# Pair-interaction kernel: bias loads moved to the sync queue, weight splits one group ahead, first-row turning at each block's start

A Trainium2 kernel in raw Bass, reviewed for correctness before it was run.

## The reference

~~~python
import numpy as np
import jax
import jax.numpy as jnp
def _softmax(x, axis=-1):
    return jax.nn.softmax(x, axis=axis)
def _gelu(x):
    return jax.nn.gelu(x, approximate=True)
def _silu(x):
    return jax.nn.silu(x)
def _sigmoid(x):
    return jax.nn.sigmoid(x)
def _layernorm(x, axis=-1, eps=1e-05):
    m = jnp.mean(x, axis=axis, keepdims=True)
    v = jnp.var(x, axis=axis, keepdims=True)
    return (x - m) / jnp.sqrt(v + eps)
def _scatter_add(tgt, idx, src, axis=0):
    return tgt.at[idx].add(src)
def _segment_sum(src, seg, n):
    return jax.ops.segment_sum(src, seg, n)
kernel_name = 'mk_rec_standalone_d1_rec_r8_7e6605'
def setup_inputs(seed: int=0):
    np.random.seed(seed)
    _w = jnp.asarray
    def _rec_inputs():
        import jax
        import jax.numpy as jnp
        _rk = jax.random.key(seed)
        r_emb_inputs = 7.22013e-05 + 1.00017 * jax.random.normal(jax.random.fold_in(_rk, 1), (2048, 16, 256), jnp.float32)
        return r_emb_inputs
    r_emb_inputs = _rec_inputs()
    def _L0_rec_setup():
        import jax, jax.numpy as jnp
        import numpy as np
        NUM_FIELDS = 16
        EMBED = 256
        BATCH = 256
        NUM_PAIRS = NUM_FIELDS * (NUM_FIELDS - 1) // 2
        key = jax.random.key(seed)
        k1, k2, k3 = jax.random.split(key, 3)
        emb_inputs = jax.random.normal(k1, (BATCH, NUM_FIELDS, EMBED), dtype=jnp.float32)
        bound = 1.0 / np.sqrt(NUM_PAIRS)
        weight = jax.random.uniform(k2, (NUM_PAIRS, EMBED, EMBED), dtype=jnp.float32, minval=-bound, maxval=bound)
        bias = jax.random.uniform(k3, (NUM_PAIRS, EMBED), dtype=jnp.float32, minval=-bound, maxval=bound)
        return {'emb_inputs': emb_inputs, 'weight': weight, 'bias': bias}
    _L0_rec_all = _L0_rec_setup()
    _L0_rec_in = {k: v for k, v in _L0_rec_all.items() if k in ('weight', 'bias')}
    del _L0_rec_all
    return {'r_emb_inputs': r_emb_inputs, 'L0_rec_weight': _L0_rec_in['weight'], 'L0_rec_bias': _L0_rec_in['bias']}
def reference(r_emb_inputs, L0_rec_weight, L0_rec_bias):
    import jax
    import jax.numpy as jnp
    def _L0_rec_ref(emb_inputs, weight, bias):
        import jax, jax.numpy as jnp
        import numpy as np
        NUM_FIELDS = 16
        EMBED = 256
        BATCH = 256
        NUM_PAIRS = NUM_FIELDS * (NUM_FIELDS - 1) // 2
        row_idx, col_idx = np.triu_indices(NUM_FIELDS, k=1)
        p = emb_inputs[:, row_idx]
        q = emb_inputs[:, col_idx]
        out = jnp.einsum('bpe,pef->bpf', p, weight) * q + bias
        return out
    y = _L0_rec_ref(r_emb_inputs, L0_rec_weight, L0_rec_bias)
    return y
_drawn_inputs = setup_inputs
def setup_inputs(seed=0):
    import zlib
    import numpy as np
    out = dict(_drawn_inputs(seed))
    spreads = {}
    factors = {}
    for name, (base, spread) in spreads.items():
        noise = np.random.default_rng([zlib.crc32(name.encode()), seed]).standard_normal(out[name].shape)
        drawn = base * np.exp(spread * noise) if base else spread * noise
        out[name] = jnp.asarray(drawn.astype(out[name].dtype))
    for name, factor in factors.items():
        out[name] = (out[name] * factor).astype(out[name].dtype)
    return out
~~~

## The kernel before

This version passed the check below.

~~~python
from contextlib import ExitStack, contextmanager
from typing import NamedTuple
import concourse.bass as bass
from concourse import mybir
F32 = mybir.dt.float32
F32R = mybir.dt.float32r
ALU = mybir.AluOpType
P = 128
FIELDS = 16
EMBED = 256
BATCH = 2048
PAIRS = FIELDS * (FIELDS - 1) // 2
BLOCKS = 2
TILES = BATCH // P // BLOCKS
STEP_TILES = 2
STEPS = TILES // STEP_TILES
CHUNKS = EMBED // P
HI, LO = 0, 1
ROWS = FIELDS - 1
EVEN_GROUPS = (FIELDS - 2) // 2
LAST_K = EVEN_GROUPS
BLOCK_GROUPS = (LAST_K + 1) ** 2
class Group(NamedTuple):
    seq: object
    before: object
    pair: object
    j: object
    width: int
    parity: int
    row: object
    next_i: object
    turns: object
    last: bool
    ahead: bool
class Walk:
    def __init__(self, eng):
        self.eng = eng
        self.seq = eng.alloc_register("groups_so_far")
        self.before = eng.alloc_register("group_before")
        self.pair = eng.alloc_register("pairs_so_far")
        eng.reg_mov(self.seq, 0)
        eng.reg_mov(self.before, 0)
    def bounded(self, value, high):
        return self.eng.bass.s_assert_within(value, 0, high, skip_runtime_bounds_check_because="the loops' ranges bound it")
    def start_block(self):
        self.eng.reg_mov(self.pair, 0)
    def one(self, group, blk, k, i, g, width, first=False, last=False):
        seq = self.eng.snap(self.bounded(self.eng.snap(self.seq), BLOCKS * BLOCK_GROUPS - 1))
        pair = self.eng.snap(self.bounded(self.eng.snap(self.pair), PAIRS - width))
        j = FIELDS - 1 if width == 1 else self.bounded(2 * k + i + 1 + 2 * g, FIELDS - width)
        before = self.eng.snap(self.before)
        ahead = not last and not (isinstance(k, int) and k == LAST_K - 1 and i == 1)
        group(Group(seq, before, pair, j, width, i, ROWS * blk + 2 * k + i, 0 if last else 2 * k + i + 1,
                    0 if last else 1 - i if first else None, last, ahead))
        self.eng.reg_mov(self.before, self.seq)
        self.eng.reg_add(self.seq, self.seq, 1)
        self.eng.reg_add(self.pair, self.pair, width)
    def row_pair(self, blk, k, group):
        if isinstance(k, int) and k == LAST_K:
            self.one(group, blk, k, 0, None, 1, last=True)
            return
        for i in range(2):
            self.one(group, blk, k, i, 0, 2, first=True)
            if not (isinstance(k, int) and k == LAST_K - 1):
                with self.eng.Fori(1, EVEN_GROUPS - k) as g:
                    self.one(group, blk, k, i, g, 2)
            if i == 0:
                self.one(group, blk, k, i, None, 1)
    def block(self, blk, group):
        with self.eng.Fori(0, LAST_K - 1) as k:
            self.row_pair(blk, k, group)
        self.row_pair(blk, LAST_K - 1, group)
        self.row_pair(blk, LAST_K, group)
def interaction_kernel(nc: bass.Bass, x: bass.AP, weight: bass.AP, bias: bass.AP, out: bass.AP):
    assert x.shape == (BATCH, FIELDS, EMBED) and weight.shape == (PAIRS, EMBED, EMBED)
    assert bias.shape == (PAIRS, EMBED) and out.shape == (BATCH, PAIRS, EMBED)
    with ExitStack() as ctx:
        def sbuf(name, shape, dtype):
            return ctx.enter_context(nc.sbuf_tensor(name, shape, dtype))
        def sem(name):
            return ctx.enter_context(nc.semaphore(name))
        rows = sbuf("rows", [P, TILES, FIELDS * EMBED], F32)
        turned = sbuf("turned", [P, 2, TILES, 2, CHUNKS, P], F32R)
        unturned = sbuf("unturned", [P, STEP_TILES, EMBED], F32)
        w_raw = sbuf("w_raw", [P, 2, 2, CHUNKS, EMBED], F32)
        w_split = sbuf("w_split", [P, 2, 2, 2, CHUNKS, EMBED], F32R)
        bias_all = sbuf("bias_all", [P, 2, 2 * EMBED], F32)
        staged = sbuf("staged", [P, STEPS, STEP_TILES, 2 * EMBED], F32)
        begun = sbuf("begun", [P, 4 + STEPS, 2], F32)
        identity = sbuf("identity", [P, P], F32)
        slots = ctx.enter_context(nc.psum_tensor("slots", [P, STEPS, STEP_TILES, 2 * EMBED], F32))
        identity_zero = sem("identity_zero")
        identity_ready = sem("identity_ready")
        x_landed = sem("x_landed")
        w_landed = sem("w_landed")
        bias_landed = sem("bias_landed")
        w_hi_ready = sem("w_hi_ready")
        unturned_ready = sem("unturned_ready")
        turned_psum = sem("turned_psum")
        turned_hi = sem("turned_hi")
        turned_lo = sem("turned_lo")
        matmul_done = sem("matmul_done")
        slot_drained = sem("slot_drained")
        w_lo_ready = sem("w_lo_ready")
        bias_added = sem("bias_added")
        stored = [sem(f"stored_{s}") for s in range(STEPS)]
        x_cols = x.rearrange("(t p) n f -> p t (n f)", p=P)
        out_cols = out.rearrange("(t p) n f -> p t (n f)", p=P)
        w_rows = weight.rearrange("n (p c) f -> p n (c f)", c=CHUNKS)
        def step_tiles(s):
            return slice(STEP_TILES * s, STEP_TILES * (s + 1))
        def turning_slot(s):
            return (s + 2) % STEPS
        block = ctx.enter_context(nc.Block())
        @block.sync
        def _(sp):
            def load_fields(blk, m):
                if not (isinstance(m, int) and blk == 0 and m == 0):
                    sp.wait_ge(x_landed, 16 * (FIELDS // 2 * blk + m))
                sp.dma_start(rows[:, :, bass.ds(2 * EMBED * m, 2 * EMBED)],
                             x_cols[:, blk * TILES:(blk + 1) * TILES, bass.ds(2 * EMBED * m, 2 * EMBED)]
                             ).then_inc(x_landed, 16)
            earlier_w_loads = sp.alloc_register("earlier_w_loads")
            def load_group(g, start=False):
                if not start:
                    sp.reg_mov(earlier_w_loads, 16 * g.seq)
                    sp.wait_ge(w_lo_ready, 1 + g.before)
                    sp.wait_ge(w_landed, earlier_w_loads)
                sp.dma_start(w_raw[:, bass.ds(g.seq % 2, 1), 0:g.width].rearrange("p o n c f -> p (o n) (c f)"),
                             w_rows[:, bass.ds(g.pair, g.width), :]).then_inc(w_landed, 16)
                if start:
                    load_fields(0, 0)
            def first_row_group(g):
                start = g.turns == 1
                load_group(g, start)
                if g.parity == 0 and g.width == 2:
                    load_fields(0, 1 if start else walk.bounded((g.j + 1) // 2, FIELDS // 2 - 1))
            def row_pair_of_block_0(k):
                def load(g):
                    load_group(g)
                    if g.turns == 0:
                        sp.wait_ge(slot_drained, STEPS * g.before)
                        load_fields(1, k - 1)
                walk.row_pair(0, k, load)
            def next_block_group(g):
                load_group(g)
                if g.turns == 1:
                    sp.wait_ge(slot_drained, STEPS + STEPS * BLOCK_GROUPS)
                    load_fields(1, LAST_K - 1)
                    load_fields(1, LAST_K)
            walk = Walk(sp)
            walk.start_block()
            walk.row_pair(0, 0, first_row_group)
            with sp.Fori(1, LAST_K - 1) as k:
                row_pair_of_block_0(k)
            row_pair_of_block_0(LAST_K - 1)
            walk.row_pair(0, LAST_K, load_group)
            walk.start_block()
            walk.row_pair(1, 0, next_block_group)
            with sp.Fori(1, LAST_K - 1) as k:
                walk.row_pair(1, k, load_group)
            walk.row_pair(1, LAST_K - 1, load_group)
            walk.row_pair(1, LAST_K, load_group)
        @block.tensor
        def _(pe):
            def turn(row, s):
                pe.wait_ge(unturned_ready, STEPS * row + s + 1)
                for t in range(STEP_TILES):
                    for c in range(CHUNKS):
                        at = P * (CHUNKS * t + c)
                        mm = pe.transpose(slots[:, turning_slot(s), 0, at:at + P],
                                          unturned[:, t, c::CHUNKS], identity[:, :])
                mm.then_inc(turned_psum, 1)
            def group(g):
                cols = g.width * EMBED
                pe.wait_ge(w_hi_ready, g.seq + 1)
                pe.wait_ge(w_lo_ready, 1 + g.seq + 1)
                weights = w_split[:, bass.ds(g.seq % 2, 1)]
                for s in range(STEPS):
                    pe.wait_ge(slot_drained, STEPS * g.seq + s + 1)
                    turnings = STEPS * (g.row if g.turns is not None else g.row + 1)
                    turnings = turnings + turning_slot(s) + 1 if s < 2 else None
                    if g.turns is not None and s >= 2:
                        turnings = STEPS * (g.row + 1) + s - 1
                    if turnings is not None:
                        pe.wait_ge(turned_hi, turnings)
                        pe.wait_ge(turned_lo, turnings)
                    for t in range(STEP_TILES):
                        sums = slots[:, s, t, 0:cols]
                        for c in range(CHUNKS):
                            for part, parts in ((HI, (HI, LO)), (LO, (HI,))):
                                p = turned[:, g.parity, STEP_TILES * s + t, part, c, :]
                                for w in parts:
                                    mm = pe.matmul(sums, p,
                                                   weights[:, :, w, 0:g.width, c, :].rearrange("p o n f -> p (o n) f"),
                                                   start=(c == 0 and part == HI and w == HI),
                                                   stop=(c == CHUNKS - 1 and part == LO))
                    mm.then_inc(matmul_done, 1)
                    if g.turns is not None:
                        pe.wait_ge(slot_drained, STEPS * g.seq + s + 3)
                        turn(g.row + 1, s)
            pe.wait_ge(identity_ready, 1)
            walk = Walk(pe)
            pe.wait_ge(slot_drained, STEPS)
            for s in range(STEPS):
                turn(0, s)
            with pe.Fori(0, BLOCKS) as blk:
                walk.start_block()
                walk.block(blk, group)
        @block.scalar
        def _(act):
            def split_turned(row, s, parity):
                act.wait_ge(turned_psum, STEPS * row + s + 1)
                nc.scalar.copy(turned[:, parity, step_tiles(s), HI].rearrange("p t c b -> p t (c b)"),
                               slots[:, turning_slot(s), 0, :].rearrange("p (t e) -> p t e", t=STEP_TILES)
                               ).then_inc(turned_hi, 1)
            def split_weights(seq, done):
                act.wait_ge(w_landed, 16 * (seq + 1))
                act.wait_ge(matmul_done, done)
                nc.scalar.copy(w_split[:, bass.ds(seq % 2, 1), HI].rearrange("p o n c f -> p (o n c f)"),
                               w_raw[:, bass.ds(seq % 2, 1)].rearrange("p o n c f -> p (o n c f)")
                               ).then_inc(w_hi_ready, 1)
            def load_biases(seq, pair, width):
                act.dma_start(bias_all[:, bass.ds(seq % 2, 1), 0:width * EMBED],
                              bias[bass.ds(pair, width), :].rearrange("n f -> (n f)").unsqueeze(0)
                              .partition_broadcast(P)).then_inc(bias_landed, 16)
            def store(blk, g, s):
                act.wait_ge(bias_added, STEPS + STEPS * g.seq + s + 1)
                act.dma_start(out_cols[:, bass.ds(blk * TILES + STEP_TILES * s, STEP_TILES),
                                       bass.ds(g.pair * EMBED, g.width * EMBED)],
                              staged[:, s, :, 0:g.width * EMBED]).then_inc(stored[s], 16)
            for s in range(STEPS):
                split_turned(0, s, 0)
            walk = Walk(act)
            with act.Fori(0, BLOCKS) as blk:
                walk.start_block()
                def group(g):
                    if not g.last:
                        width = 2 if g.ahead else 1
                        act.wait_ge(bias_landed, 16 * (g.seq + 1))
                        load_biases(g.seq + 1, walk.bounded(g.pair + g.width, PAIRS - width), width)
                    if g.turns is not None:
                        split_turned(g.row + 1, 0, g.turns)
                    for s in range(STEPS):
                        if g.turns is not None and s < STEPS - 1:
                            split_turned(g.row + 1, s + 1, g.turns)
                        if s == STEPS - 2 and g.ahead:
                            split_weights(g.seq + 2, STEPS + STEPS * g.seq + STEPS)
                        store(blk, g, s)
                load_biases(BLOCK_GROUPS * blk, 0, 2)
                for n in range(2):
                    split_weights(BLOCK_GROUPS * blk + n, STEPS + STEPS * BLOCK_GROUPS * blk)
                walk.block(blk, group)
            for s in range(STEPS):
                act.wait_ge(stored[s], 16 + 16 * BLOCKS * BLOCK_GROUPS)
        @block.vector
        def _(dve):
            def fetch(i, s):
                nc.vector.tensor_copy(unturned[:], rows[:, step_tiles(s), bass.ds(i * EMBED, EMBED)]
                                      ).then_inc(unturned_ready, 1)
            def split_turned(row, s, parity):
                dve.wait_ge(turned_hi, STEPS * row + s + 1)
                high = turned[:, parity, step_tiles(s), HI].rearrange("p t c b -> p t (c b)")
                nc.vector.tensor_tensor(turned[:, parity, step_tiles(s), LO].rearrange("p t c b -> p t (c b)"),
                                        slots[:, turning_slot(s), 0, :].rearrange("p (t e) -> p t e", t=STEP_TILES),
                                        high.bitcast(F32), ALU.subtract).then_inc(turned_lo, 1)
            def split_weights(seq):
                dve.wait_ge(w_hi_ready, seq + 1)
                half = w_split[:, bass.ds(seq % 2, 1)]
                nc.vector.tensor_tensor(half[:, :, LO].rearrange("p o n c f -> p (o n c f)"),
                                        w_raw[:, bass.ds(seq % 2, 1)].rearrange("p o n c f -> p (o n c f)"),
                                        half[:, :, HI].rearrange("p o n c f -> p (o n c f)").bitcast(F32),
                                        ALU.subtract).then_inc(w_lo_ready, 1)
            counts = [(slot_drained, STEPS), (matmul_done, STEPS), (bias_added, STEPS), (w_lo_ready, 1)]
            for n, (count, value) in enumerate(counts + [(x, 16) for x in stored]):
                nc.vector.memset(begun[:, n], 0.0).then_inc(count, value)
            dve.wait_ge(x_landed, 16)
            for s in range(STEPS):
                fetch(0, s)
                split_turned(0, s, 0)
            walk = Walk(dve)
            with dve.Fori(0, BLOCKS) as blk:
                walk.start_block()
                def group(g):
                    cols = g.width * EMBED
                    if g.last:
                        dve.wait_ge(x_landed, 16 * (FIELDS // 2 + 1))
                    if g.turns is not None:
                        fetch(g.next_i, 0)
                    dve.wait_ge(x_landed, 16 * (FIELDS // 2 * blk + (g.j + g.width - 1) // 2 + 1))
                    for s in range(STEPS):
                        dve.wait_ge(matmul_done, STEPS + STEPS * g.seq + s + 1)
                        dve.wait_ge(stored[s], 16 + 16 * g.seq)
                        nc.vector.tensor_tensor(staged[:, s, :, 0:cols], slots[:, s, :, 0:cols],
                                                rows[:, step_tiles(s), bass.ds(g.j * EMBED, cols)],
                                                ALU.mult).then_inc(slot_drained, 1)
                        if g.turns is not None:
                            split_turned(g.row + 1, s, g.turns)
                            if s + 1 < STEPS:
                                fetch(g.next_i, s + 1)
                    if g.ahead:
                        split_weights(g.seq + 2)
                for n in range(2):
                    split_weights(BLOCK_GROUPS * blk + n)
                walk.block(blk, group)
        @block.gpsimd
        def _(pool):
            nc.gpsimd.memset(identity[:], 0.0).then_inc(identity_zero, 1)
            pool.wait_ge(identity_zero, 1)
            nc.gpsimd.affine_select(out=identity[:], in_=identity[:], compare_op=ALU.not_equal, fill=1.0,
                                    base=0, pattern=[[-1, P]], channel_multiplier=1).then_inc(identity_ready, 1)
            products = [pool.alloc_register(f"products_{n}") for n in range(2)]
            pool.reg_mov(products[0], STEPS + 1)
            def group(g):
                cols = g.width * EMBED
                biases = bias_all[:, bass.ds(g.seq % 2, 1), 0:cols].to_broadcast([P, STEP_TILES, cols])
                pool.wait_ge(bias_landed, 16 * (g.seq + 1))
                for s in range(STEPS):
                    pool.wait_ge(slot_drained, products[s % 2])
                    pool.reg_add(products[(s + 1) % 2], products[s % 2], 1)
                    nc.gpsimd.tensor_tensor(staged[:, s, :, 0:cols], staged[:, s, :, 0:cols], biases,
                                            ALU.add).then_inc(bias_added, 1)
            walk = Walk(pool)
            with pool.Fori(0, BLOCKS) as blk:
                walk.start_block()
                walk.block(blk, group)
def kernel(r_emb_inputs, L0_rec_weight, L0_rec_bias):
    import numpy as np
    import concourse.bacc as bacc
    from concourse.bass_utils import run_bass_kernel_spmd
    nc = bacc.Bacc("TRN2", target_bir_lowering=False, num_devices=1)
    arrays, aps = {}, []
    for name, a in (("x", r_emb_inputs), ("weight", L0_rec_weight), ("bias", L0_rec_bias)):
        a = np.ascontiguousarray(a)
        arrays[name] = a
        aps.append(nc.dram_tensor(name, a.shape, F32, kind="ExternalInput").ap())
    out = nc.dram_tensor("out", (BATCH, PAIRS, EMBED), F32, kind="ExternalOutput").ap()
    interaction_kernel(nc, *aps, out)
    return run_bass_kernel_spmd(nc, [arrays], core_ids=[0]).results[0]["out"]
~~~

## The change

The kernel multiplies each field's embeddings by per-pair weights, using split float32r products. It then multiplies by the partner field, adds the bias and stores, over two batch blocks of 64 groups. This version simplifies the schedule: every block turns its own row 0 before its first group, where the previous block's last group used to do it. Weights are split one group ahead, and bias loads are issued by the sync engine beside the weight loads. The group record shrinks to `first` and `last` flags.

~~~diff
--- before.py
+++ after.py
@@ -28,11 +28,10 @@
     width: int
     parity: int
     row: object
     next_i: object
-    turns: object
+    first: bool
     last: bool
-    ahead: bool
 class Walk:
     def __init__(self, eng):
         self.eng = eng
         self.seq = eng.alloc_register("groups_so_far")
@@ -48,11 +47,9 @@
         seq = self.eng.snap(self.bounded(self.eng.snap(self.seq), BLOCKS * BLOCK_GROUPS - 1))
         pair = self.eng.snap(self.bounded(self.eng.snap(self.pair), PAIRS - width))
         j = FIELDS - 1 if width == 1 else self.bounded(2 * k + i + 1 + 2 * g, FIELDS - width)
         before = self.eng.snap(self.before)
-        ahead = not last and not (isinstance(k, int) and k == LAST_K - 1 and i == 1)
-        group(Group(seq, before, pair, j, width, i, ROWS * blk + 2 * k + i, 0 if last else 2 * k + i + 1,
-                    0 if last else 1 - i if first else None, last, ahead))
+        group(Group(seq, before, pair, j, width, i, ROWS * blk + 2 * k + i, 2 * k + i + 1, first, last))
         self.eng.reg_mov(self.before, self.seq)
         self.eng.reg_add(self.seq, self.seq, 1)
         self.eng.reg_add(self.pair, self.pair, width)
     def row_pair(self, blk, k, group):
@@ -119,33 +116,40 @@
                     sp.wait_ge(x_landed, 16 * (FIELDS // 2 * blk + m))
                 sp.dma_start(rows[:, :, bass.ds(2 * EMBED * m, 2 * EMBED)],
                              x_cols[:, blk * TILES:(blk + 1) * TILES, bass.ds(2 * EMBED * m, 2 * EMBED)]
                              ).then_inc(x_landed, 16)
-            earlier_w_loads = sp.alloc_register("earlier_w_loads")
+            earlier_loads = sp.alloc_register("earlier_loads")
             def load_group(g, start=False):
+                sp.reg_mov(earlier_loads, 16 * g.seq)
                 if not start:
-                    sp.reg_mov(earlier_w_loads, 16 * g.seq)
                     sp.wait_ge(w_lo_ready, 1 + g.before)
-                    sp.wait_ge(w_landed, earlier_w_loads)
+                    sp.wait_ge(w_landed, earlier_loads)
                 sp.dma_start(w_raw[:, bass.ds(g.seq % 2, 1), 0:g.width].rearrange("p o n c f -> p (o n) (c f)"),
                              w_rows[:, bass.ds(g.pair, g.width), :]).then_inc(w_landed, 16)
                 if start:
                     load_fields(0, 0)
+                else:
+                    sp.wait_ge(bias_added, STEPS + STEPS * g.before)
+                    sp.wait_ge(bias_landed, earlier_loads)
+                sp.dma_start(bias_all[:, bass.ds(g.seq % 2, 1), 0:g.width * EMBED],
+                             bias[bass.ds(g.pair, g.width), :].rearrange("n f -> (n f)")
+                             .unsqueeze(0).partition_broadcast(P)
+                             ).then_inc(bias_landed, 16)
             def first_row_group(g):
-                start = g.turns == 1
+                start = g.parity == 0 and g.first
                 load_group(g, start)
                 if g.parity == 0 and g.width == 2:
                     load_fields(0, 1 if start else walk.bounded((g.j + 1) // 2, FIELDS // 2 - 1))
             def row_pair_of_block_0(k):
                 def load(g):
                     load_group(g)
-                    if g.turns == 0:
+                    if g.parity == 1 and g.first:
                         sp.wait_ge(slot_drained, STEPS * g.before)
                         load_fields(1, k - 1)
                 walk.row_pair(0, k, load)
             def next_block_group(g):
                 load_group(g)
-                if g.turns == 1:
+                if g.parity == 0 and g.first:
                     sp.wait_ge(slot_drained, STEPS + STEPS * BLOCK_GROUPS)
                     load_fields(1, LAST_K - 1)
                     load_fields(1, LAST_K)
             walk = Walk(sp)
@@ -162,9 +166,9 @@
             walk.row_pair(1, LAST_K - 1, load_group)
             walk.row_pair(1, LAST_K, load_group)
         @block.tensor
         def _(pe):
-            def turn(row, s):
+            def turn(row, s, parity):
                 pe.wait_ge(unturned_ready, STEPS * row + s + 1)
                 for t in range(STEP_TILES):
                     for c in range(CHUNKS):
                         at = P * (CHUNKS * t + c)
@@ -177,11 +181,11 @@
                 pe.wait_ge(w_lo_ready, 1 + g.seq + 1)
                 weights = w_split[:, bass.ds(g.seq % 2, 1)]
                 for s in range(STEPS):
                     pe.wait_ge(slot_drained, STEPS * g.seq + s + 1)
-                    turnings = STEPS * (g.row if g.turns is not None else g.row + 1)
+                    turnings = STEPS * (g.row if g.first or g.last else g.row + 1)
                     turnings = turnings + turning_slot(s) + 1 if s < 2 else None
-                    if g.turns is not None and s >= 2:
+                    if g.first and s >= 2:
                         turnings = STEPS * (g.row + 1) + s - 1
                     if turnings is not None:
                         pe.wait_ge(turned_hi, turnings)
                         pe.wait_ge(turned_lo, turnings)
@@ -195,18 +199,18 @@
                                                    weights[:, :, w, 0:g.width, c, :].rearrange("p o n f -> p (o n) f"),
                                                    start=(c == 0 and part == HI and w == HI),
                                                    stop=(c == CHUNKS - 1 and part == LO))
                     mm.then_inc(matmul_done, 1)
-                    if g.turns is not None:
+                    if g.first:
                         pe.wait_ge(slot_drained, STEPS * g.seq + s + 3)
-                        turn(g.row + 1, s)
+                        turn(g.row + 1, s, 1 - g.parity)
             pe.wait_ge(identity_ready, 1)
             walk = Walk(pe)
-            pe.wait_ge(slot_drained, STEPS)
-            for s in range(STEPS):
-                turn(0, s)
             with pe.Fori(0, BLOCKS) as blk:
                 walk.start_block()
+                pe.wait_ge(slot_drained, STEPS + STEPS * BLOCK_GROUPS * blk)
+                for s in range(STEPS):
+                    turn(ROWS * blk, s, 0)
                 walk.block(blk, group)
         @block.scalar
         def _(act):
             def split_turned(row, s, parity):
@@ -219,38 +223,28 @@
                 act.wait_ge(matmul_done, done)
                 nc.scalar.copy(w_split[:, bass.ds(seq % 2, 1), HI].rearrange("p o n c f -> p (o n c f)"),
                                w_raw[:, bass.ds(seq % 2, 1)].rearrange("p o n c f -> p (o n c f)")
                                ).then_inc(w_hi_ready, 1)
-            def load_biases(seq, pair, width):
-                act.dma_start(bias_all[:, bass.ds(seq % 2, 1), 0:width * EMBED],
-                              bias[bass.ds(pair, width), :].rearrange("n f -> (n f)").unsqueeze(0)
-                              .partition_broadcast(P)).then_inc(bias_landed, 16)
             def store(blk, g, s):
                 act.wait_ge(bias_added, STEPS + STEPS * g.seq + s + 1)
                 act.dma_start(out_cols[:, bass.ds(blk * TILES + STEP_TILES * s, STEP_TILES),
                                        bass.ds(g.pair * EMBED, g.width * EMBED)],
                               staged[:, s, :, 0:g.width * EMBED]).then_inc(stored[s], 16)
-            for s in range(STEPS):
-                split_turned(0, s, 0)
             walk = Walk(act)
             with act.Fori(0, BLOCKS) as blk:
                 walk.start_block()
                 def group(g):
+                    if g.first:
+                        split_turned(g.row + 1, 0, 1 - g.parity)
                     if not g.last:
-                        width = 2 if g.ahead else 1
-                        act.wait_ge(bias_landed, 16 * (g.seq + 1))
-                        load_biases(g.seq + 1, walk.bounded(g.pair + g.width, PAIRS - width), width)
-                    if g.turns is not None:
-                        split_turned(g.row + 1, 0, g.turns)
+                        split_weights(g.seq + 1, STEPS + STEPS * g.seq)
                     for s in range(STEPS):
-                        if g.turns is not None and s < STEPS - 1:
-                            split_turned(g.row + 1, s + 1, g.turns)
-                        if s == STEPS - 2 and g.ahead:
-                            split_weights(g.seq + 2, STEPS + STEPS * g.seq + STEPS)
+                        if g.first and s < STEPS - 1:
+                            split_turned(g.row + 1, s + 1, 1 - g.parity)
                         store(blk, g, s)
-                load_biases(BLOCK_GROUPS * blk, 0, 2)
-                for n in range(2):
-                    split_weights(BLOCK_GROUPS * blk + n, STEPS + STEPS * BLOCK_GROUPS * blk)
+                for s in range(STEPS):
+                    split_turned(ROWS * blk, s, 0)
+                split_weights(BLOCK_GROUPS * blk, STEPS + STEPS * BLOCK_GROUPS * blk)
                 walk.block(blk, group)
             for s in range(STEPS):
                 act.wait_ge(stored[s], 16 + 16 * BLOCKS * BLOCK_GROUPS)
         @block.vector
@@ -273,36 +267,33 @@
                                         ALU.subtract).then_inc(w_lo_ready, 1)
             counts = [(slot_drained, STEPS), (matmul_done, STEPS), (bias_added, STEPS), (w_lo_ready, 1)]
             for n, (count, value) in enumerate(counts + [(x, 16) for x in stored]):
                 nc.vector.memset(begun[:, n], 0.0).then_inc(count, value)
-            dve.wait_ge(x_landed, 16)
-            for s in range(STEPS):
-                fetch(0, s)
-                split_turned(0, s, 0)
             walk = Walk(dve)
             with dve.Fori(0, BLOCKS) as blk:
                 walk.start_block()
                 def group(g):
                     cols = g.width * EMBED
-                    if g.last:
-                        dve.wait_ge(x_landed, 16 * (FIELDS // 2 + 1))
-                    if g.turns is not None:
+                    if g.first:
                         fetch(g.next_i, 0)
                     dve.wait_ge(x_landed, 16 * (FIELDS // 2 * blk + (g.j + g.width - 1) // 2 + 1))
                     for s in range(STEPS):
                         dve.wait_ge(matmul_done, STEPS + STEPS * g.seq + s + 1)
                         dve.wait_ge(stored[s], 16 + 16 * g.seq)
                         nc.vector.tensor_tensor(staged[:, s, :, 0:cols], slots[:, s, :, 0:cols],
                                                 rows[:, step_tiles(s), bass.ds(g.j * EMBED, cols)],
                                                 ALU.mult).then_inc(slot_drained, 1)
-                        if g.turns is not None:
-                            split_turned(g.row + 1, s, g.turns)
+                        if g.first:
+                            split_turned(g.row + 1, s, 1 - g.parity)
                             if s + 1 < STEPS:
                                 fetch(g.next_i, s + 1)
-                    if g.ahead:
-                        split_weights(g.seq + 2)
-                for n in range(2):
-                    split_weights(BLOCK_GROUPS * blk + n)
+                        if s == 1 and not g.last:
+                            split_weights(g.seq + 1)
+                dve.wait_ge(x_landed, 16 * (FIELDS // 2 * blk + 1))
+                for s in range(STEPS):
+                    fetch(0, s)
+                    split_turned(ROWS * blk, s, 0)
+                split_weights(BLOCK_GROUPS * blk)
                 walk.block(blk, group)
         @block.gpsimd
         def _(pool):
             nc.gpsimd.memset(identity[:], 0.0).then_inc(identity_zero, 1)
~~~

## The check

The check is the build for the chip, then a run in the instruction-level simulator with its race detector on. The run must end, and the outputs must be finite and agree with the reference within bounds. The ways it can end:

A. it passes
B. a data race: two accesses to the same memory (SBUF, PSUM or DRAM) that nothing orders, a PSUM bank conflict among them
C. a semaphore race: a wait that different increments can meet, or an increment or clear that is not ordered with a wait and can change what the wait sees
D. deadlock or hang: instructions wait on each other for ever, whether the build finds the cycle, the simulator stops, or the run times out
E. NaN or inf turns up in an output or on the way
F. wrong values: finite, but they differ from the reference by more than the check allows
G. a read of memory that was never written or still holds another tile's data, or an access out of bounds
H. the build refuses the kernel: no space, an operand or instruction that the hardware rules do not allow, or a check of the builder such as low-precision accumulation
I. the chip stops the program with an error

## The review, before the run

**Bias buffer (new owner, riskiest).**
- `bias_all[seq % 2]` was last read by Pool for group seq-2. The sync engine waits `bias_added, STEPS + STEPS * g.before`. With before = seq-1 that is the base 4 plus 4(seq-1), so groups 0..seq-2 are added.
- At seq 1 the value is 4, met by the DVE memset. Pool's first increment needs `slot_drained` 5, which follows that memset in DVE order, so no other increment can meet the wait.
- `bias_landed >= 16*seq` precedes each load, so only one load is in flight on that semaphore. The DMA page of the Trainium skill warns that two in-flight DMAs sharing a semaphore can satisfy a wait early; that cannot happen here.
- `before` is not reset by `start_block`, so at seq 64 it is 63.

**Weights.**
- `w_raw` reuse waits `w_lo_ready >= 1 + before`, so groups up to seq-2 are split. Low follows high, which covers ACT's read too.
- ACT writes `w_split[(seq+1) % 2]` after `matmul_done >= 4 + 4*seq`, so group seq-1, the last reader of that half, is finished.
- The last group skips the split, and the block start does group 64*blk. `w_hi_ready` and `w_lo_ready` therefore advance once per group and match PE's `g.seq + 1` and `1 + g.seq + 1`.

**Turning counts.**
- Rows 0..14 give 60 increments on `unturned_ready`, `turned_psum`, `turned_hi` and `turned_lo`. Row 0 is turned at block start, and rows 1..14 come from the `first` groups of rows 0..13.
- Block 1 begins at `ROWS * blk` = 15, expecting 61..64, which fits because the last group no longer turns anything.

**PSUM slots.**
- At block 1, PE waits `slot_drained` 260, so all 64 groups are drained before row 15 is turned into slots 2, 3, 0, 1.
- A first group of row r waits for 4r+3 and 4r+4 at s = 0, 1 (slots 0, 1), then 4(r+1)+1 and +2 at s = 2, 3 (slots 2, 3).
- The last group keeps `g.row` through `g.first or g.last`. It needs 59 and 60 within block 0, both produced by group 62. Slots 2 and 3 were already cleared in group 62.
- PE waits on both high and low, so ACT and DVE have both left the bank.

**`turned` and `unturned` reuse.**
- Row 15 overwrites parity 0, last read by row 14. PE order puts the transposes after those matmuls, and ACT waits on `turned_psum`.
- Each `fetch` follows `split_turned` of the previous step, which implies that the transposes have read `unturned`.

**Field rows.**
- Block 1's `fetch(0, s)` waits `x_landed` 144, the ninth load, issued at k = 1 of block 0.
- Fields 12..15 are overwritten only after `slot_drained` 260.
- The waits for `j` are unchanged, and row 1's field arrives in the same load as field 0.

**Deadlock hunt (least trusted place).** In a first group, ACT runs turn 0, `split_weights(seq+1)`, turn 1, store 0, turn 2, and so on.
- Turn 0 needs only PE step 0.
- The split needs w(seq+1). The sync engine issues it after group seq's bias load, which waits only on groups up to seq-2.
- DVE at s = 1 needs turn 1's high part, then `w_hi_ready`; ACT has already passed the split.
- DVE at s = 2 needs turn 2, which sits behind store 0. Store 0 needs only step 0's multiply and Pool's add.
- At the boundary, the sync engine loads group 64 and stops for 260. Block 0 needs nothing past group 63, and group 65 is first wanted inside group 64. No cycle appears.
- In row 0, field m = g+1 is loaded behind `bias_added` of groups up to g-2, which need only earlier fields.

**Build and shapes.** The `Group` arguments match the new field order, and no use of `turns` or `ahead` remains. The bias access pattern is the one ACT used, moved to another HWDGE queue. `pair` is bounded by `PAIRS - width`. The sync engine carries a few more register expressions, a small risk. SBUF and PSUM allocations are unchanged.

**Numerics.** The three-product split and its start flags are untouched. Width-1 groups still copy an older second weight, which was written earlier and is not used in the product.

Chances: A 88%, B 3%, C 2%, D 3%, E 0.5%, F 1%, G 1%, H 1%, I 0.5%.

Forecast: A

## The result

The version passed the check.

## Why

**Bias buffer.** Group seq overwrites the half of `bias_all` that Pool last read in group seq-2. Before the load, the sync engine runs `sp.wait_ge(bias_added, STEPS + STEPS * g.before)`. With `before` = seq-1 the value is 4 + 4(seq-1), so groups 0 to seq-2 have been added. Without the leading `STEPS` the wait would prove only groups up to seq-3, and the load could race Pool's read of that half (not run). `sp.wait_ge(bias_landed, earlier_loads)` keeps one bias load in flight, so Pool's `16 * (g.seq + 1)` can only mean its own load.

**Weight halves.** ACT writes half (seq+1) % 2 of `w_split`, which group seq-1 read last. `split_weights(g.seq + 1, STEPS + STEPS * g.seq)` waits until all four steps of group seq-1 are done.
- One group lower, at `STEPS * g.seq`, this wait would no longer cover group seq-1's matmuls (not run). ACT's stores of group seq-1, earlier in its code, would still cover them: the last one waits for `bias_added` 4 + 4·seq, which follows that group's multiplies and so its matmuls.
- One group higher, it would deadlock in a first group (not run). In ACT's code the split stands before `split_turned(g.row + 1, s + 1, ...)`. In PE's code the step-3 matmuls stand behind a wait for `turned_hi` 4(row+1)+2, which is that second turning. ACT would wait for step 3's `matmul_done` while PE waited for ACT.

`w_raw` is reloaded only after `w_lo_ready` reaches 1 + `before`. That covers both readers, since the low split waits for the high one.

**One split per group.** Group 63 skips its split through `not g.last`, on ACT and on DVE, and the head of block 1 does group 64. Without that test group 64 would be split twice. Group 127 would also wait on ACT for `w_landed` 16·129, while only 128 weight loads are issued: a hang (not run).

**Turning counts.** Each block turns 15 rows in four steps, so each of the four turning semaphores rises by 60. Row 0 is turned at the block head, and rows 1 to 14 by the first groups of rows 0 to 13. Block 1 starts at `ROWS * blk` = 15 and uses counts 61 to 64. With a constant row 0 there, `unturned_ready` would already satisfy PE, and it could transpose before the fetch (not run).

The last group no longer turns anything, so its wait must stay on its own row. `STEPS * (g.row if g.first or g.last else g.row + 1)` gives 59 and 60 in block 0, which group 62's turnings supply. Without `or g.last` it would ask for 63. In PE's code group 63 stands before the row-15 turn that would supply 63, so PE would wait on its own later work (not run).

**Block boundary.** PE waits for `slot_drained` 260 before it reuses the slots. The order is held a second way: `unturned_ready` 61 comes from a DVE fetch placed after all of group 63's multiplies. DVE's fetch waits for `x_landed` 144, the ninth field load, issued in block 0 at k = 1. Fields 12 to 15 are overwritten only after 260.

**Mixed increments.** `bias_added` and `matmul_done` each get 4 from a DVE memset and then counts from another engine. Pool's first add needs a DVE multiply, and PE's first counted matmul needs DVE's first low split. Both follow the memsets in DVE's code.

**What is not settled.** The pass shows that the whole holds. No run leaves out a single wait, so the need for each one is reasoned from the code. The numerical margin and the effect on speed are not shown.

## On a chip

A simulator pass leaves open the speed of the new schedule and the error of the float32r split on silicon; nothing shown settles either. The Trainium skill's page "PSUM — Partial Sum Buffer" says that two engines in one bank and quadrant at once raise an error on the chip. The code orders such pairs by semaphores, for example DVE's `turned_hi` wait behind ACT's read, but no chip run is shown.

## The review in hindsight

The forecast was right. Two steps decided it. The first was the turning count, which saw that the last group's wait stays at 59 and 60 through `g.first or g.last`, and that block 1 needs 61 to 64 because nothing turns a row at the end of block 0. The second was the walk through ACT's order in a first group, which showed that the weight load the split needs is not held up by group seq's own products, and that store 0, which stands ahead of turn 2, needs only step 0's work.

There is one real gap. The review worked out the mix of increments from two engines for `bias_added` only. `matmul_done` also takes 4 from a DVE memset before PE counts on it, and the change moves ACT's waits on it, though each weight split still waits for the same count as before. It is safe because PE's first matmul needs `w_lo_ready` 2, which follows the memsets on DVE, but the review did not write that down.

It also gave the 260 wait as what protects the slots at the block boundary, without noting that `unturned_ready` 61 already implies the drain, through DVE's program order. That does not affect the verdict.

## What to carry to other kernels

When work moves from the end of one loop trip to the head of the next, recount every semaphore per trip and check the first and last groups separately; a wait that names the next row must change when the last group stops producing it. When a prefetch distance shrinks from two to one, redo both sides of the wait: low enough not to depend on work queued behind it, high enough to cover the buffer's last reader. When DMAs share a semaphore and a wait counts only the earlier one, keep one in flight: the Trainium skill's page "DMA: Bandwidth & Descriptors" says that a later transfer's early increments can otherwise meet an earlier one's wait.
